# A change to a kernel

A Trainium2 kernel in Tile for eight cores. Each change is traced through the code before it is run; then its result is given, and at the end why.

## The inputs

From the reference program:

~~~python
kernel_name = 'mk_decoder_postln_d1_seqx_r2_06634d'
~~~

The reference program's inputs, by name, type and shape, before any split over the cores:

~~~text
x: bfloat16 [8, 512, 512]
ctx_2048: bfloat16 [8, 512, 1024]
mask_BxS2_fk1: bfloat16 [8, 512]
L0_attn_pos: bfloat16 [1023, 1, 512]
L0_attn_in_proj_weight: bfloat16 [1536, 512]
L0_attn_in_proj_bias: bfloat16 [1536]
L0_attn_pos_proj_weight: bfloat16 [512, 512]
L0_attn_pos_proj_bias: bfloat16 [512]
L0_attn_out_proj_weight: bfloat16 [512, 512]
L0_attn_out_proj_bias: bfloat16 [512]
L0_attn_r_w_bias: bfloat16 [16, 32]
L0_attn_r_r_bias: bfloat16 [16, 32]
L0_xattn_W_src: bfloat16 [1024, 1024]
L0_xattn_b_src: bfloat16 [1024]
L0_xattn_W_tgt: bfloat16 [512, 512]
L0_xattn_b_tgt: bfloat16 [512]
L0_xattn_W_out: bfloat16 [512, 1024]
L0_xattn_b_out: bfloat16 [512]
L0_ffn_w1: bfloat16 [2048, 512]
L0_ffn_b1: bfloat16 [2048]
L0_ffn_w2: bfloat16 [512, 2048]
L0_ffn_b2: bfloat16 [512]
~~~

## The kernel

This version passes the check below.

~~~python
import numpy as np
import ml_dtypes
import concourse.bass as bass
from concourse import mybir
F32 = mybir.dt.float32
BF = mybir.dt.bfloat16
F16 = mybir.dt.float16
ALU = mybir.AluOpType
ACT = mybir.ActivationFunctionType
AX = mybir.AxisListType
ALL8 = ("core_a", "core_b", "hbm")
GROUPS = [list(range(8))]
def input_shard_spec():
    return {
        "x": (None, ALL8, None),
        "ctx_2048": (ALL8, None, None),
        "mask_BxS2_fk1": (ALL8, None),
        "L0_attn_pos_proj_bias": (ALL8,),
        "L0_attn_pos_proj_weight": (ALL8, None),
        "L0_attn_out_proj_weight": (ALL8, None),
        "L0_xattn_W_src": (ALL8, None),
        "L0_xattn_W_tgt": (ALL8, None),
        "L0_xattn_W_out": (ALL8, None),
        "L0_ffn_w1": (ALL8, None),
        "L0_ffn_w2": (None, ALL8),
    }
def _consts():
    bf = ml_dtypes.bfloat16
    ident = np.eye(128, dtype=np.float32).astype(bf)
    rel = np.zeros((128, 4, 4, 4, 8), np.float32)
    for hg in range(4):
        for h4 in range(4):
            for j in range(8):
                rel[hg * 32 + h4 * 8 + j, h4, hg, :, j] = 1.0
    ind = np.zeros((128, 128), np.float32)
    for q in range(128):
        ind[(q % 32) // 8, q] = 1.0
    neg = np.zeros((128, 16, 4, 8), np.float32)
    for p in range(4):
        neg[p] = -1e30
        neg[p, :, p, :] = 0.0
    bm = np.zeros((128, 32), np.float32)
    for h4 in range(4):
        bm[32 * h4 : 32 * h4 + 32, 8 * h4 : 8 * h4 + 8] = 1.0
    bo = np.zeros((128, 4, 8), np.float32)
    for m in range(4):
        bo[0:64, m, 2 * m] = 1.0
        bo[64:128, m, 2 * m + 1] = 1.0
    rest = np.concatenate([ind, bm, rel.reshape(128, 512), neg.reshape(128, 512), bo.reshape(128, 32)], axis=1)
    return ident, rest.astype(bf)
def kernel(tc, ins, outs):
    nc = tc.nc
    out = outs[0]
    c_ident, c_rest = _consts()
    d_ident = nc.inline_tensor(c_ident, name="c_ident")
    d_rest = nc.inline_tensor(c_rest, name="c_rest")
    from contextlib import ExitStack
    with ExitStack() as es:
        P = es.enter_context(tc.sbuf_pool(name="persist", bufs=1))
        W2 = es.enter_context(tc.sbuf_pool(name="work2", bufs=2))
        W4 = es.enter_context(tc.sbuf_pool(name="work4", bufs=4))
        PS = es.enter_context(tc.psum_pool(name="ps", bufs=3))
        PB = es.enter_context(tc.psum_pool(name="pb", bufs=2))
        PT = es.enter_context(tc.psum_pool(name="pt", bufs=1))
        def psb(name="ps"):
            return PS.tile([128, 512], F32, name=name, tag="ps")
        def psc(name="st", dt=F32):
            return PB.tile([128, 2, 512], dt, name=name, tag="st")
        one1 = P.tile([1, 128], BF, name="one1")
        nc.vector.memset(one1[:], 1.0)
        one8 = P.tile([8, 1], BF, name="one8")
        nc.vector.memset(one8[:], 1.0)
        mhalf = P.tile([128, 1], F32, name="mhalf")
        nc.vector.memset(mhalf[:], -0.5)
        warm = P.tile([1, 1], F32, name="warm")
        nc.scalar.activation(warm[:], mhalf[0:1, :], ACT.Exp)
        ident = P.tile([128, 128], BF, name="ident")
        nc.sync.dma_start(out=ident[:], in_=d_ident[:, :])
        xn = P.tile([128, 4, 512], BF, name="xn", tag="t5")
        natI = P.tile([128, 12, 512], BF, name="natI", tag="gA")
        wi = ins["L0_attn_in_proj_weight"]
        def load_i(c):
            nc.sync.dma_start(
                out=natI[:, 4 * c : 4 * c + 4, :],
                in_=wi[512 * c : 512 * c + 512, :].rearrange("(m p) e -> p m e", p=128),
            )
        for i in range(4):
            nc.sync.dma_start(
                out=xn[:, i, :],
                in_=ins["x"][:, 16 * i : 16 * i + 16, :].rearrange("t s e -> s t e"),
            )
        natP = P.tile([64, 512], BF, name="natP", tag="np")
        nc.scalar.dma_start(out=natP[:], in_=ins["L0_attn_pos_proj_weight"][:, :])
        posn = P.tile([16, 512], BF, name="posn")
        nc.scalar.dma_start(out=posn[0:15, :], in_=ins["L0_attn_pos"][0:15, :, :].rearrange("r o e -> r (o e)"))
        load_i(0)
        load_i(1)
        brow = P.tile([64, 128], BF, name="brow")
        def bload(r0, n, src, eng=None):
            (eng or nc.sync).dma_start(out=brow[r0 : r0 + n, :], in_=src.rearrange("(c p) -> c p", p=128))
        bload(0, 8, ins["L0_attn_in_proj_bias"][0:1024], nc.scalar)
        bload(8, 4, ins["L0_attn_r_w_bias"][:, :].rearrange("h d -> (h d)"), nc.scalar)
        bload(12, 4, ins["L0_attn_r_r_bias"][:, :].rearrange("h d -> (h d)"), nc.scalar)
        for k in range(2):
            nc.scalar.dma_start(
                out=brow[16:17, 64 * k : 64 * k + 64],
                in_=ins["L0_attn_pos_proj_bias"][:].rearrange("(o p) -> o p", o=1),
            )
        rows = P.tile([1, 4, 512], BF, name="rows")
        def rload(k, src, eng):
            eng.dma_start(out=rows[:, k, :], in_=src.rearrange("(o p) -> o p", o=1))
        rload(0, ins["L0_attn_in_proj_bias"][1024:1536], nc.scalar)
        natS = P.tile([128, 1024], BF, name="natS", tag="u4")
        nc.sync.dma_start(out=natS[:], in_=ins["L0_xattn_W_src"][:, :])
        load_i(2)
        crest = P.tile([128, 1216], BF, name="crest")
        nc.sync.dma_start(out=crest[:], in_=d_rest[:, :])
        cind = crest[:, 0:128]
        cbm = crest[:, 128:160]
        crel = crest[:, 160:672].rearrange("p (r c) -> p r c", r=4)
        cneg = crest[:, 672:1184]
        cbo = crest[:, 1184:1216].rearrange("p (m h) -> p m h", m=4)
        natW = P.tile([128, 3072], BF, name="natW", tag="t6")
        natC = natW[:, 0:512]
        nc.sync.dma_start(out=natC[0:64, :], in_=ins["L0_attn_out_proj_weight"][:, :])
        nc.sync.dma_start(out=natC[64:128, :], in_=ins["L0_xattn_W_tgt"][:, :])
        ctxn = P.tile([128, 4, 1024], BF, name="ctxn", tag="gC")
        nc.sync.dma_start(out=ctxn[:], in_=ins["ctx_2048"][0, :, :].rearrange("(i p) f -> p i f", p=128))
        natD = natW[:, 512:1024]
        nc.sync.dma_start(out=natD[0:64, :], in_=ins["L0_xattn_W_out"][:, 0:512])
        nc.sync.dma_start(out=natD[64:128, :], in_=ins["L0_xattn_W_out"][:, 512:1024])
        nat1 = natW[:, 1024:2048].rearrange("p (a e) -> p a e", a=2)
        nc.sync.dma_start(out=nat1, in_=ins["L0_ffn_w1"][:, :].rearrange("(a p) e -> p a e", p=128))
        nat2 = natW[:, 2048:3072].rearrange("p (d h) -> p d h", d=4)
        nc.sync.dma_start(out=nat2, in_=ins["L0_ffn_w2"][:, :].rearrange("(d p) h -> p d h", p=128))
        brow2 = P.tile([64, 128], BF, name="brow2")
        def bload2(r0, n, src):
            nc.sync.dma_start(out=brow2[r0 : r0 + n, :], in_=src.rearrange("(c p) -> c p", p=128))
        bload2(0, 4, ins["L0_xattn_b_src"][0:512])
        bload2(4, 4, ins["L0_xattn_b_tgt"][:])
        bload2(8, 16, ins["L0_ffn_b1"][:])
        bload2(24, 4, ins["mask_BxS2_fk1"][0, :])
        rload(1, ins["L0_attn_out_proj_bias"][:], nc.sync)
        rload(2, ins["L0_xattn_b_src"][512:1024], nc.sync)
        rload(3, ins["L0_xattn_b_out"][:], nc.sync)
        maskb = P.tile([128, 512], BF, name="maskb")
        nc.sync.dma_start(out=maskb[:], in_=ins["mask_BxS2_fk1"][0, :].partition_broadcast(128))
        b2b = P.tile([128, 512], BF, name="b2b")
        nc.sync.dma_start(out=b2b[:], in_=ins["L0_ffn_b2"][:].partition_broadcast(128))
        flip = [0]
        def evac(dst, src):
            flip[0] ^= 1
            if flip[0]:
                nc.vector.tensor_copy(dst, src)
            else:
                nc.scalar.copy(dst, src)
        def tp(blocks, kind="tp"):
            pool = {"tp": PT, "st": PB, "ps": PS}[kind]
            t = pool.tile([128, len(blocks), 128], BF, name="t_" + kind, tag=kind)
            for k, b in enumerate(blocks):
                n = b.shape[0]
                nc.tensor.transpose(t[:, k, 0:n], b, ident[0:n, 0:n])
            return t
        wI = P.tile([128, 4, 1536], BF, name="wI", tag="gB")
        xT = P.tile([128, 4, 512], BF, name="xT")
        def in_t(m, kind):
            t = tp([natI[:, m, 128 * e : 128 * e + 128] for e in range(4)], kind)
            evac(wI[:, :, 128 * m : 128 * m + 128], t[:])
        for i in range(4):
            t = tp([xn[:, i, 128 * e : 128 * e + 128] for e in range(4)], ("ps", "st")[i % 2])
            evac(xT[:, :, 128 * i : 128 * i + 128], t[:])
        bt_ps = PT.tile([128, 17], BF, name="bt_ps", tag="tp")
        nc.tensor.transpose(bt_ps[:, 0:17], brow[0:17, :], ident[0:17, 0:17])
        bT = P.tile([128, 17], F32, name="bT")
        nc.vector.tensor_copy(bT[:], bt_ps[:])
        bqw = P.tile([128, 4], F32, name="bqw")
        nc.vector.tensor_tensor(bqw[:], bT[:, 0:4], bT[:, 8:12], ALU.add)
        bqr = P.tile([128, 4], F32, name="bqr")
        nc.vector.tensor_tensor(bqr[:], bT[:, 0:4], bT[:, 12:16], ALU.add)
        for m in range(4):
            in_t(m, ("ps", "st")[m % 2])
        posT = P.tile([128, 4, 16], BF, name="posT")
        t = tp([posn[0:15, 128 * e : 128 * e + 128] for e in range(4)])
        nc.vector.tensor_copy(posT[:, :, 0:15], t[:, :, 0:15])
        sP = P.tile([128, 4, 2, 64], BF, name="sP")
        t = tp([natP[:, 128 * e : 128 * e + 128] for e in range(4)])
        nc.vector.tensor_copy(sP[:, :, 0, :], t[:, :, 0:64])
        nc.scalar.copy(sP[:, :, 1, :], t[:, :, 0:64])
        pps = PS.tile([128, 16], F32, name="pps", tag="ps")
        for e in range(4):
            nc.tensor.matmul(pps[:, 0:15], sP[:, e, :, :].rearrange("p a f -> p (a f)"), posT[:, e, 0:15], start=(e == 0), stop=(e == 3))
        pmine = P.tile([128, 16], BF, name="pmine")
        nc.vector.memset(pmine[:], 0.0)
        nc.vector.tensor_scalar(pmine[:, 0:15], pps[:, 0:15], bT[:, 16:17], None, ALU.add)
        pall = P.tile([128, 8, 16], BF, name="pall")
        with tc.collective(replica_groups=GROUPS, shared_outs=[pall[:]], sems=1) as cc:
            inc = cc.remote_dma_broadcast_einops(pall[:], pmine[:], remote_sem=cc.sems[0], repeat="R p f -> S p R f")
            cc.wait_inc(cc.sems[0], inc, acquire=[pall[:]])
        qq = P.tile([128, 2, 4, 512], BF, name="qq", tag="qq")
        qT = qq[:, 0, :, :]
        qrT = qq[:, 1, :, :]
        kT = P.tile([128, 4, 512], BF, name="kT", tag="t1")
        vS = P.tile([128, 4, 512], BF, name="vS", tag="t2")
        for m in range(4):
            ps = psb()
            for e in range(4):
                nc.tensor.matmul(ps[:], wI[:, e, 128 * m : 128 * m + 128], xT[:, e, :], start=(e == 0), stop=(e == 3))
            nc.scalar.activation(qT[:, m, :], ps[:], ACT.Identity, bias=bqw[:, m : m + 1])
            nc.vector.tensor_scalar(qrT[:, m, :], ps[:], bqr[:, m : m + 1], None, ALU.add)
        sSrc = P.tile([128, 8, 128], BF, name="sSrc", tag="u0")
        sO = P.tile([128, 4, 64], BF, name="sO")
        sT = P.tile([128, 4, 64], BF, name="sT")
        sD = P.tile([128, 4, 128], BF, name="sD", tag="u3")
        s1 = P.tile([128, 4, 256], BF, name="s1", tag="u1")
        s2 = P.tile([128, 2, 512], F16, name="s2", tag="u2")
        wSrc = P.tile([128, 8, 8, 128], BF, name="wSrc", tag="gW")
        wO = P.tile([128, 8, 4, 64], BF, name="wO")
        wT = P.tile([128, 4, 8, 64], BF, name="wT")
        wD = P.tile([128, 8, 4, 128], BF, name="wD")
        w1 = P.tile([128, 8, 4, 256], BF, name="w1")
        w2 = P.tile([128, 8, 2, 512], F16, name="w2")
        t = tp([natS[:, 128 * f : 128 * f + 128] for f in range(8)], "st")
        nc.vector.tensor_copy(sSrc[:, 0:4, :], t[:, 0:4, :])
        nc.scalar.copy(sSrc[:, 4:8, :], t[:, 4:8, :])
        for m in range(4, 8):
            in_t(m, ("ps", "st")[m % 2])
        for m in range(4):
            ps = psb()
            for e in range(4):
                nc.tensor.matmul(ps[:], wI[:, e, 512 + 128 * m : 512 + 128 * m + 128], xT[:, e, :], start=(e == 0), stop=(e == 3))
            nc.scalar.activation(kT[:, m, :], ps[:], ACT.Identity, bias=bT[:, 4 + m : 5 + m])
        t = tp([natC[:, 128 * f : 128 * f + 128] for f in range(4)] + [natD[:, 128 * f : 128 * f + 128] for f in range(4)], "st")
        nc.vector.tensor_copy(sO[:], t[:, 0:4, 0:64])
        nc.vector.tensor_copy(sT[:], t[:, 0:4, 64:128])
        nc.scalar.copy(sD[:], t[:, 4:8, :])
        with tc.collective(
            replica_groups=GROUPS,
            shared_outs=[wSrc[:], wO[:], wT[:], wD[:]],
            sems=4,
        ) as cc:
            sends = [
                (wSrc, sSrc, "R p e f -> S p R e f"),
                (wO, sO, "R p e f -> S p R e f"),
                (wT, sT, "R p e f -> S p e R f"),
                (wD, sD, "R p e f -> S p R e f"),
            ]
            incs = []
            for k, (d, s, pat) in enumerate(sends):
                incs.append(cc.remote_dma_broadcast_einops(d[:], s[:], remote_sem=cc.sems[k], repeat=pat))
            for k, (d, s, pat) in enumerate(sends):
                cc.wait_inc(cc.sems[k], incs[k], acquire=[d[:]])
        bt2 = PT.tile([128, 28], BF, name="bt2", tag="tp")
        nc.tensor.transpose(bt2[:], brow2[0:28, :], ident[0:28, 0:28])
        bU = P.tile([128, 28], F32, name="bU")
        nc.vector.tensor_copy(bU[:], bt2[:])
        maskp = bU[:, 24:28]
        cT = P.tile([128, 8, 512], BF, name="cT", tag="gD")
        for i in range(4):
            t = tp([ctxn[:, i, 128 * f : 128 * f + 128] for f in range(8)], "ps")
            nc.vector.tensor_copy(cT[:, 0:4, 128 * i : 128 * i + 128], t[:, 0:4, :])
            nc.scalar.copy(cT[:, 4:8, 128 * i : 128 * i + 128], t[:, 4:8, :])
        psb15 = P.tile([128, 4, 15], BF, name="psb15")
        pbd = P.tile([128, 8, 4, 4, 8], BF, name="pbd")
        pav = pall[:].rearrange("p (g a) f -> p g a f", a=2)
        for a in range(2):
            nc.vector.tensor_copy(psb15[64 * a : 64 * a + 64, :, :], pav[64 * a : 64 * a + 64, :, a, 0:15])
        for i in range(8):
            nc.vector.tensor_tensor(
                pbd[:, i, :, :, :],
                psb15[:, :, 7 - i : 15 - i].unsqueeze(2).to_broadcast([128, 4, 4, 8]),
                cbm.rearrange("p (h j) -> p h j", h=4).unsqueeze(1).to_broadcast([128, 4, 4, 8]),
                ALU.mult,
            )
        hps = psb("hps")
        hv = hps[:].rearrange("p (s t) -> p t s", t=8)
        for hg in range(4):
            qv = qrT[:, hg, :].rearrange("p (s t) -> p t s", t=8)
            for i in range(8):
                nc.tensor.matmul(
                    hv[32 * hg : 32 * hg + 32, i, :], pbd[:, i, hg, :, :].rearrange("p h j -> p (h j)"), qv[:, i, :], start=True, stop=True
                )
        hsb = P.tile([128, 512], BF, name="hsb")
        nc.vector.tensor_copy(hsb[:], hps[:])
        ctxT = P.tile([128, 4, 512], BF, name="ctxT", tag="t3")
        scale1 = float(1.0 / np.sqrt(32.0))
        pT = P.tile([128, 4, 512], BF, name="pT", tag="t4")
        for rr in range(2):
            st = psc("sps")
            for r in (2 * rr, 2 * rr + 1):
                sp = st[:, r % 2, :]
                nc.tensor.matmul(sp, cind, cneg, start=True, stop=False, skip_group_check=True)
                for i in range(4):
                    nc.tensor.matmul(
                        sp[:, 128 * i : 128 * i + 128], hsb[:, 128 * i : 128 * i + 128], crel[:, r, :],
                        start=False, stop=False, skip_group_check=True,
                    )
                for i in range(4):
                    for hg in range(4):
                        for j in range(4):
                            tok = slice(128 * i + 32 * j, 128 * i + 32 * j + 32)
                            co = 128 * i + 32 * hg
                            nc.tensor.matmul(
                                sp[32 * j : 32 * j + 32, co : co + 32],
                                qT[32 * r : 32 * r + 32, hg, tok], kT[32 * r : 32 * r + 32, hg, tok],
                                start=False, stop=True, skip_group_check=True,
                                tile_position=(32 * r, 32 * j),
                            )
            for r in (2 * rr, 2 * rr + 1):
                s3 = st[:, r % 2, :].rearrange("p (g k) -> p g k", k=32)
                mx = W2.tile([128, 16], F32, name="mx")
                nc.vector.tensor_reduce(mx[:], s3, AX.X, ALU.max)
                d = W4.tile([128, 16, 32], F32, name="dsub", tag="f0")
                nc.vector.tensor_tensor(d[:], s3, mx[:].unsqueeze(2).to_broadcast([128, 16, 32]), ALU.subtract)
                ex = W2.tile([128, 16, 32], F32, name="ex", tag="ex")
                nc.scalar.activation(ex[:], d[:], ACT.Exp, scale=scale1)
                sm = W2.tile([128, 16], F32, name="sm")
                nc.vector.tensor_reduce(sm[:], ex[:], AX.X, ALU.add)
                rs = W2.tile([128, 16], F32, name="rs")
                nc.vector.reciprocal(rs[:], sm[:])
                pn = W4.tile([128, 16, 32], BF, name="pn", tag="h0")
                eng = nc.gpsimd if r < 2 else nc.vector
                eng.tensor_tensor(pn[:], ex[:], rs[:].unsqueeze(2).to_broadcast([128, 16, 32]), ALU.mult)
                nc.vector.transpose(pT[:, r, :], pn[:].rearrange("p g k -> p (g k)"))
        for m in range(8, 12):
            in_t(m, "ps")
        for i in range(4):
            ps = psb()
            nc.tensor.matmul(ps[:], one1[:], rows[:, 0, :], start=True, stop=False)
            for e in range(4):
                nc.tensor.matmul(ps[:], xT[:, e, 128 * i : 128 * i + 128], wI[:, e, 1024:1536], start=False, stop=(e == 3))
            nc.scalar.copy(vS[:, i, :], ps[:])
        KT = P.tile([128, 4, 512], BF, name="KT", tag="KT")
        def k_proj(m):
            ps = psb()
            for f in range(8):
                nc.tensor.matmul(ps[:], wSrc[:, m, f, :], cT[:, f, :], start=(f == 0), stop=(f == 7))
            nc.vector.scalar_tensor_tensor(KT[:, m, :], ps[:], bU[:, m : m + 1], maskb[:], ALU.add, ALU.mult)
        k_proj(0)
        k_proj(1)
        negm = P.tile([128, 512], BF, name="negm")
        nc.vector.tensor_scalar(negm[:], maskb[:], 0.0, -1e30, ALU.is_equal, ALU.mult)
        V = P.tile([128, 4, 8, 65], BF, name="V")
        nc.vector.tensor_scalar(
            V[:, :, :, 64], maskp.unsqueeze(2).to_broadcast([128, 4, 8]), 0.0, None, ALU.not_equal
        )
        def v_proj(i):
            ps = psb()
            nc.tensor.matmul(ps[:], one1[:], rows[:, 2, :], start=True, stop=False)
            for f in range(8):
                nc.tensor.matmul(ps[:], cT[:, f, 128 * i : 128 * i + 128], wSrc[:, 4:8, f, :], start=False, stop=(f == 7))
            nc.scalar.activation(
                V[:, i, :, 0:64], ps[:].rearrange("p (h d) -> p h d", h=8), ACT.Copy, scale=maskp[:, i : i + 1]
            )
        def head_norms(t, name):
            nps = psb()
            for m in range(4):
                sq = W4.tile([128, 512], BF, name="sq", tag="h0")
                nc.gpsimd.tensor_tensor(sq[:], t[:, m, :], t[:, m, :], ALU.mult)
                nc.tensor.matmul(nps[0:8, :], cbo[:, m, :], sq[:], start=(m == 0), stop=(m == 3))
            mxn = P.tile([8, 1], F32, name=name)
            nc.vector.tensor_reduce(mxn[:], nps[0:8, :], AX.X, ALU.max)
            return mxn
        ops = [psc("ops") for _ in range(2)]
        for r in range(4):
            for i in range(4):
                for hg in range(4):
                    for j in range(4):
                        co = 128 * i + 32 * hg
                        ho = 128 * hg + 32 * r
                        nc.tensor.matmul(
                            ops[j // 2][32 * r : 32 * r + 32, j % 2, co : co + 32],
                            vS[32 * j : 32 * j + 32, i, ho : ho + 32],
                            pT[32 * j : 32 * j + 32, r, co : co + 32],
                            start=True, stop=True, skip_group_check=True,
                            tile_position=(32 * j, 32 * r),
                        )
        for j in range(4):
            evac(
                ctxT[:].rearrange("p g (i j q) -> p j i g q", i=4, j=4)[:, j, :, :, :],
                ops[j // 2][:, j % 2, :].rearrange("p (i g q) -> p i g q", i=4, g=4),
            )
        def layernorm(r, dst, act=False):
            st = W4.tile([128, 6], F32, name="st")
            nc.vector.bn_stats(st[:], r)
            mv = W4.tile([128, 2], F32, name="mv")
            nc.vector.bn_aggr(mv[:], st[:])
            rstd = W4.tile([128, 1], F32, name="rstd")
            ve = W4.tile([128, 1], F32, name="ve")
            nc.vector.tensor_scalar(ve[:], mv[:, 1:2], 1e-5, None, ALU.add)
            nc.gpsimd.tensor_tensor(rstd[:], ve[:], mhalf[:], ALU.pow)
            if act:
                nmr = W4.tile([128, 1], F32, name="nmr")
                nc.vector.scalar_tensor_tensor(nmr[:], mv[:, 0:1], -1.0, rstd[:], ALU.mult, ALU.mult)
                nc.scalar.activation(dst, r, ACT.Identity, bias=nmr[:], scale=rstd[:])
            else:
                nc.vector.tensor_scalar(dst, r, mv[:, 0:1], rstd[:], ALU.subtract, ALU.mult)
        sA = P.tile([128, 8, 4, 64], BF, name="sA", tag="t5")
        xA = P.tile([128, 4, 8, 64], BF, name="xA", tag="xA")
        for i in range(4):
            ps = psb()
            nc.tensor.matmul(ps[:], one1[:], rows[:, 1, :], start=True, stop=False, skip_group_check=True)
            for e in range(4):
                nc.tensor.matmul(
                    ps[:, 128 * e : 128 * e + 128], xT[:, e, 128 * i : 128 * i + 128], ident[:],
                    start=False, stop=False, skip_group_check=True,
                )
            for e in range(4):
                nc.tensor.matmul(ps[:], ctxT[:, e, 128 * i : 128 * i + 128], wO[:, :, e, :], start=False, stop=(e == 3), skip_group_check=True)
            if i == 2:
                k_proj(2)
                k_proj(3)
            x1 = W4.tile([128, 512], BF, name="x1", tag="h0")
            layernorm(ps[:], x1[:], act=(i % 2 == 1))
            t = tp([x1[:, 128 * e : 128 * e + 128] for e in range(4)], "st")
            evac(
                sA[:, :, :, 16 * i : 16 * i + 16],
                t[:].rearrange("p e (s t) -> p t e s", t=8),
            )
        for i in range(4):
            v_proj(i)
        with tc.collective(replica_groups=GROUPS, shared_outs=[xA[:]], sems=1) as cc:
            inc = cc.remote_dma_broadcast_einops(xA[:], sA[:], remote_sem=cc.sems[0], rearrange="R p S e f -> S p e R f")
            cc.wait_inc(cc.sems[0], inc, acquire=[xA[:]])
        t = tp([nat1[:, a, 128 * e : 128 * e + 128] for e in range(4) for a in range(2)])
        s1v = s1[:].rearrange("p e (a f) -> p (e a) f", a=2)
        nc.vector.tensor_scalar(s1v[:, 0:4, :], t[:, 0:4, :], 256.0, None, ALU.mult)
        nc.scalar.activation(s1v[:, 4:8, :], t[:, 4:8, :], ACT.Copy, scale=256.0)
        n2 = natW[:, 2048:3072]
        m2 = P.tile([128, 1024], F32, name="m2", tag="t3")
        ss2 = P.tile([128, 1024], F32, name="ss2", tag="t4")
        q2 = P.tile([128, 4, 256], F16, name="q2", tag="u4")
        nc.vector.scalar_tensor_tensor(ss2[:], n2, -1.0, n2, ALU.mult, ALU.max)
        nc.vector.tensor_scalar(m2[:], ss2[:], 1.5 * 2.0**-6, 2.0**28, ALU.max, ALU.mult)
        nc.vector.scalar_tensor_tensor(ss2[:], n2, 256.0, m2[:], ALU.mult, ALU.add)
        nc.vector.tensor_tensor(q2[:].rearrange("p d h -> p (d h)"), m2[:], ss2[:], ALU.subtract)
        ident16 = P.tile([128, 128], F16, name="ident16")
        nc.vector.tensor_copy(ident16[:], ident[:])
        t = PS.tile([128, 8, 128], F16, name="tp2", tag="ps")
        for a in range(2):
            for d in range(4):
                nc.tensor.transpose(t[:, a * 4 + d, :], q2[:, d, 128 * a : 128 * a + 128], ident16[:])
        nc.vector.tensor_copy(s2[:, 0, :], t[:, 0:4, :].rearrange("p a b -> p (a b)"))
        nc.scalar.copy(s2[:, 1, :], t[:, 4:8, :].rearrange("p a b -> p (a b)"))
        with tc.collective(replica_groups=GROUPS, shared_outs=[w1[:], w2[:]], sems=2) as cc:
            incs = [
                cc.remote_dma_broadcast_einops(d[:], sh[:], remote_sem=cc.sems[k], repeat="R p e f -> S p R e f")
                for k, (d, sh) in enumerate(((w1, s1), (w2, s2)))
            ]
            cc.wait_inc(cc.sems[0], incs[0], acquire=[w1[:]])
            cc.wait_inc(cc.sems[1], incs[1], acquire=[w2[:]])
        QT = P.tile([128, 4, 512], BF, name="QT", tag="t6")
        for m in range(4):
            ps = psb()
            for e in range(4):
                nc.tensor.matmul(ps[:], wT[:, e, 2 * m : 2 * m + 2, :].rearrange("p r f -> p (r f)"), xA[:, e, :, :], start=(e == 0), stop=(e == 3))
            nc.vector.scalar_tensor_tensor(QT[:, m, :], ps[:], bU[:, 4 + m : 5 + m], maskb[:], ALU.add, ALU.mult)
        nk = head_norms(KT, "nk")
        nq = head_norms(QT, "nq")
        okh = P.tile([8, 1], BF, name="okh")
        pr = P.tile([8, 1], F32, name="pr")
        nc.vector.tensor_tensor(pr[:], nq[:], nk[:], ALU.mult)
        nc.vector.tensor_scalar(okh[:], pr[:], 230400.0, None, ALU.is_le)
        okp = psb("okp")
        nc.tensor.matmul(okp[0:1, 0:1], okh[:], one8[:], start=True, stop=True)
        oki = P.tile([1, 1], mybir.dt.int32, name="oki")
        nc.vector.tensor_copy(oki[:], okp[0:1, 0:1])
        upd = P.tile([128, 4, 512], BF, name="upd", tag="t2")
        for half in range(2):
            if half == 1:
                okr = nc.values_load(oki[0:1, 0:1], min_val=0, max_val=8)
            for m in range(4):
                pts = []
                for kk in range(2):
                    st = psc()
                    for k in range(2):
                        kt = 2 * kk + k
                        for a in range(2):
                            hp = slice(64 * a, 64 * a + 64)
                            nc.tensor.matmul(
                                st[:, a, 256 * k : 256 * k + 256], KT[hp, m, 128 * kt : 128 * kt + 128],
                                QT[hp, m, 256 * half : 256 * half + 256], start=True, stop=True, skip_group_check=True,
                            )
                    pt = W4.tile([128, 2, 2, 256], BF, name="pt", tag="pt")
                    nc.scalar.activation(pt[:].rearrange("p a k q -> p a (k q)"), st[:], ACT.Exp, scale=0.125)
                    pts.append(pt)
                av = PS.tile([128, 2, 2, 65], F32, name="av", tag="ps")
                first = True
                for kt in range(4):
                    for a in range(2):
                        for q in range(2):
                            nc.tensor.matmul(
                                av[:, a, q, :], pts[kt // 2][:, a, kt % 2, 128 * q : 128 * q + 128], V[:, kt, 2 * m + a, :],
                                start=first, stop=(kt == 3), skip_group_check=True,
                            )
                            first = False
                rs = W2.tile([128, 2, 2], F32, name="rs2")
                nc.vector.reciprocal(rs[:], av[:, :, :, 64])
                nc.vector.tensor_tensor(
                    upd[:, 2 * half : 2 * half + 2, 128 * m : 128 * m + 128].rearrange("p q (a d) -> p a q d", a=2),
                    av[:, :, :, 0:64], rs[:].unsqueeze(3).to_broadcast([128, 2, 2, 64]), ALU.mult,
                )
        with tc.If(okr < 8):
            for i in range(4):
                ups = psb("ups")
                sums = W2.tile([128, 8], F32, name="sums")
                for hh in range(4):
                    ss = psc()
                    pes = []
                    for a in range(2):
                        h = 2 * hh + a
                        hp = slice(64 * a, 64 * a + 64)
                        nc.tensor.matmul(ss[:, a, :], QT[hp, hh, 128 * i : 128 * i + 128], KT[hp, hh, :], start=True, stop=True)
                        sm_ = W4.tile([128, 512], F32, name="smask", tag="f0")
                        nmx = W4.tile([128, 1], F32, name="nmx")
                        nc.vector.tensor_tensor_reduce(
                            sm_[:], ss[:, a, :], negm[:], -0.125, 3e38, ALU.add, ALU.min, nmx[:]
                        )
                        pe = W4.tile([128, 512], BF, name="pe", tag="h0")
                        nc.scalar.activation(pe[:], sm_[:], ACT.Exp, bias=nmx[:], scale=-1.0, accum_out=sums[:, h : h + 1])
                        pes.append(pe)
                    t = tp([pe[:, 128 * k : 128 * k + 128] for pe in pes for k in range(4)])
                    pet = W4.tile([128, 8, 128], BF, name="pet", tag="pt")
                    evac(pet[:], t[:])
                    for a in range(2):
                        h = 2 * hh + a
                        for k in range(4):
                            nc.tensor.matmul(
                                ups[:, 64 * h : 64 * h + 64], pet[:, 4 * a + k, :], V[:, k, h, 0:64],
                                start=(k == 0), stop=(k == 3), skip_group_check=True,
                            )
                rs = W2.tile([128, 8], F32, name="rs3")
                nc.vector.reciprocal(rs[:], sums[:])
                nc.vector.tensor_tensor(
                    upd[:, i, :].rearrange("p (h d) -> p h d", h=8), ups[:].rearrange("p (h d) -> p h d", h=8),
                    rs[:].unsqueeze(2).to_broadcast([128, 8, 64]), ALU.mult,
                )
        updT = P.tile([128, 4, 512], BF, name="updT", tag="t1")
        x2 = P.tile([128, 4, 512], BF, name="x2", tag="t3")
        x2T = P.tile([128, 4, 512], BF, name="x2T", tag="t4")
        for i in range(4):
            t = tp([upd[:, i, 128 * e : 128 * e + 128] for e in range(4)])
            evac(updT[:, :, 128 * i : 128 * i + 128], t[:])
            ps = psb()
            nc.tensor.matmul(ps[:], one1[:], rows[:, 3, :], start=True, stop=False, skip_group_check=True)
            for e in range(4):
                x1t = xA[:, e, 2 * i : 2 * i + 2, :].rearrange("p r f -> p (r f)")
                nc.tensor.matmul(ps[:], x1t, wD[:, :, e, 0:64], start=False, stop=False, skip_group_check=True)
                nc.tensor.matmul(ps[:, 128 * e : 128 * e + 128], x1t, ident[:], start=False, stop=False, skip_group_check=True)
            for e in range(4):
                nc.tensor.matmul(ps[:], updT[:, e, 128 * i : 128 * i + 128], wD[:, :, e, 64:128], start=False, stop=(e == 3), skip_group_check=True)
            layernorm(ps[:], x2[:, i, :], act=True)
            t = tp([x2[:, i, 128 * e : 128 * e + 128] for e in range(4)])
            evac(x2T[:, :, 128 * i : 128 * i + 128], t[:])
        b1a = P.tile([128, 16], F32, name="b1a")
        nc.vector.tensor_scalar(b1a[:], bU[:, 8:24], 256.0, None, ALU.mult)
        b1b = P.tile([128, 16], F32, name="b1b")
        nc.vector.tensor_scalar(b1b[:], bU[:, 8:24], 2.0**28, None, ALU.mult)
        b2q = P.tile([128, 512], F16, name="b2q", tag="np")
        nc.vector.tensor_copy(b2q[:], b2b[:])
        hq = P.tile([128, 16, 512], F16, name="hq", tag="gW")
        for half in range(2):
            tk = slice(256 * half, 256 * half + 256)
            for c4 in range(4):
                st = psc("f1")
                ra = P.tile([128, 2, 512], F32, name=f"ra{c4}", tag=("t5", "t6")[c4 % 2])
                rb = P.tile([128, 2, 512], F32, name=f"rb{c4}", tag=("qq", "KT")[c4 % 2])
                for b in range(4):
                    c = 4 * c4 + b
                    sl = (slice(None), b // 2, slice(256 * (b % 2), 256 * (b % 2) + 256))
                    for e in range(4):
                        nc.tensor.matmul(
                            st[sl], w1[:, c // 2, e, 128 * (c % 2) : 128 * (c % 2) + 128], x2T[:, e, tk],
                            start=(e == 0), stop=(e == 3), skip_group_check=True,
                        )
                    if b % 2:
                        nc.vector.tensor_scalar(ra[sl], st[sl], b1a[:, c : c + 1], 0.0, ALU.add, ALU.max)
                    else:
                        nc.scalar.activation(ra[sl], st[sl], ACT.Relu, bias=b1a[:, c : c + 1])
                    nc.scalar.activation(rb[sl], st[sl], ACT.Relu, bias=b1b[:, c : c + 1], scale=2.0**20)
                nc.vector.scalar_tensor_tensor(ra[:], rb[:], 2.0**22, ra[:], ALU.max, ALU.add)
                nc.vector.scalar_tensor_tensor(
                    hq[:, 4 * c4 : 4 * c4 + 4, tk], rb[:].rearrange("p a (b t) -> p (a b) t", b=2), 2.0**22,
                    ra[:].rearrange("p a (b t) -> p (a b) t", b=2), ALU.max, ALU.subtract,
                )
            for i in (2 * half, 2 * half + 1):
                ps = psb()
                for c in range(16):
                    nc.tensor.matmul(ps[:], hq[:, c, 128 * i : 128 * i + 128], w2[:, c // 2, c % 2, :], start=(c == 0), stop=(c == 15))
                o16 = W4.tile([128, 512], F16, name="o16", tag="h0")
                nc.vector.scalar_tensor_tensor(o16[:], ps[:], 2.0**-16, b2q[:], ALU.mult, ALU.add)
                r3 = W4.tile([128, 512], F32, name="r3", tag="f0")
                nc.vector.tensor_tensor(r3[:], o16[:], x2[:, i, :], ALU.add)
                x3 = P.tile([128, 512], BF, name=f"x3_{i}", tag=f"u{i}")
                layernorm(r3[:], x3[:])
                fin = P.tile([128, 8, 512], BF, name=f"fin{i}", tag=("gA", "gB", "gC", "gD")[i])
                with tc.collective(replica_groups=GROUPS, shared_outs=[fin[:]], sems=1) as cc:
                    inc = cc.remote_dma_broadcast_einops(fin[:], x3[:], remote_sem=cc.sems[0], repeat="R p f -> S p R f")
                    cc.wait_inc(cc.sems[0], inc, acquire=[fin[:]])
                nc.sync.dma_start(out=out[:, 128 * i : 128 * i + 128, :].rearrange("r p f -> p r f"), in_=fin[:])
~~~

## The check

Each version is built for the chip and then run in the instruction-level simulator with its race detector on. The run must end, and the outputs must be finite and agree with the reference within bounds. A version can fail by a data race, a semaphore race, a deadlock, NaN or inf, wrong values, a read of memory that it has not written, or a refusal by the build. The simulator fills memory that was never written with NaN and refuses most reads of bytes that still belong to an earlier tile. Tile gives a tile its slot at its first write; tiles of one tag take their slots in the order in which the code first writes them, while other ready work may be reordered; a deadlock over slots is found when the kernel is built.

## Change 1, to the kernel above

~~~diff
--- before.py
+++ after.py
@@ -80,10 +80,11 @@
         natI = P.tile([128, 12, 512], BF, name="natI", tag="gA")
         wi = ins["L0_attn_in_proj_weight"]
         def load_i(c):
-            nc.sync.dma_start(
-                out=natI[:, 4 * c : 4 * c + 4, :],
-                in_=wi[512 * c : 512 * c + 512, :].rearrange("(m p) e -> p m e", p=128),
-            )
+            for m in (4 * c, 4 * c + 2):
+                nc.sync.dma_start(
+                    out=natI[:, m : m + 2, :],
+                    in_=wi[128 * m : 128 * m + 256, :].rearrange("(m p) e -> p m e", p=128),
+                )
         for i in range(4):
             nc.sync.dma_start(
                 out=xn[:, i, :],
@@ -177,8 +178,21 @@
         nc.vector.tensor_tensor(bqw[:], bT[:, 0:4], bT[:, 8:12], ALU.add)
         bqr = P.tile([128, 4], F32, name="bqr")
         nc.vector.tensor_tensor(bqr[:], bT[:, 0:4], bT[:, 12:16], ALU.add)
+        in_t(0, "ps")
+        in_t(1, "st")
+        qq = P.tile([128, 2, 4, 512], BF, name="qq", tag="qq")
+        qT = qq[:, 0, :, :]
+        qrT = qq[:, 1, :, :]
+        kT = P.tile([128, 4, 512], BF, name="kT", tag="t1")
+        vS = P.tile([128, 4, 512], BF, name="vS", tag="t2")
         for m in range(4):
-            in_t(m, ("ps", "st")[m % 2])
+            if m < 2:
+                in_t(m + 2, "st")
+            ps = psb()
+            for e in range(4):
+                nc.tensor.matmul(ps[:], wI[:, e, 128 * m : 128 * m + 128], xT[:, e, :], start=(e == 0), stop=(e == 3))
+            nc.scalar.activation(qT[:, m, :], ps[:], ACT.Identity, bias=bqw[:, m : m + 1])
+            nc.vector.tensor_scalar(qrT[:, m, :], ps[:], bqr[:, m : m + 1], None, ALU.add)
         posT = P.tile([128, 4, 16], BF, name="posT")
         t = tp([posn[0:15, 128 * e : 128 * e + 128] for e in range(4)])
         nc.vector.tensor_copy(posT[:, :, 0:15], t[:, :, 0:15])
@@ -196,17 +210,6 @@
         with tc.collective(replica_groups=GROUPS, shared_outs=[pall[:]], sems=1) as cc:
             inc = cc.remote_dma_broadcast_einops(pall[:], pmine[:], remote_sem=cc.sems[0], repeat="R p f -> S p R f")
             cc.wait_inc(cc.sems[0], inc, acquire=[pall[:]])
-        qq = P.tile([128, 2, 4, 512], BF, name="qq", tag="qq")
-        qT = qq[:, 0, :, :]
-        qrT = qq[:, 1, :, :]
-        kT = P.tile([128, 4, 512], BF, name="kT", tag="t1")
-        vS = P.tile([128, 4, 512], BF, name="vS", tag="t2")
-        for m in range(4):
-            ps = psb()
-            for e in range(4):
-                nc.tensor.matmul(ps[:], wI[:, e, 128 * m : 128 * m + 128], xT[:, e, :], start=(e == 0), stop=(e == 3))
-            nc.scalar.activation(qT[:, m, :], ps[:], ACT.Identity, bias=bqw[:, m : m + 1])
-            nc.vector.tensor_scalar(qrT[:, m, :], ps[:], bqr[:, m : m + 1], None, ALU.add)
         sSrc = P.tile([128, 8, 128], BF, name="sSrc", tag="u0")
         sO = P.tile([128, 4, 64], BF, name="sO")
         sT = P.tile([128, 4, 64], BF, name="sT")
@@ -249,16 +252,14 @@
                 incs.append(cc.remote_dma_broadcast_einops(d[:], s[:], remote_sem=cc.sems[k], repeat=pat))
             for k, (d, s, pat) in enumerate(sends):
                 cc.wait_inc(cc.sems[k], incs[k], acquire=[d[:]])
-        bt2 = PT.tile([128, 28], BF, name="bt2", tag="tp")
-        nc.tensor.transpose(bt2[:], brow2[0:28, :], ident[0:28, 0:28])
-        bU = P.tile([128, 28], F32, name="bU")
-        nc.vector.tensor_copy(bU[:], bt2[:])
-        maskp = bU[:, 24:28]
-        cT = P.tile([128, 8, 512], BF, name="cT", tag="gD")
+        for m in range(8, 12):
+            in_t(m, "ps")
         for i in range(4):
-            t = tp([ctxn[:, i, 128 * f : 128 * f + 128] for f in range(8)], "ps")
-            nc.vector.tensor_copy(cT[:, 0:4, 128 * i : 128 * i + 128], t[:, 0:4, :])
-            nc.scalar.copy(cT[:, 4:8, 128 * i : 128 * i + 128], t[:, 4:8, :])
+            ps = psb()
+            nc.tensor.matmul(ps[:], one1[:], rows[:, 0, :], start=True, stop=False)
+            for e in range(4):
+                nc.tensor.matmul(ps[:], xT[:, e, 128 * i : 128 * i + 128], wI[:, e, 1024:1536], start=False, stop=(e == 3))
+            nc.scalar.copy(vS[:, i, :], ps[:])
         psb15 = P.tile([128, 4, 15], BF, name="psb15")
         pbd = P.tile([128, 8, 4, 4, 8], BF, name="pbd")
         pav = pall[:].rearrange("p (g a) f -> p g a f", a=2)
@@ -321,14 +322,16 @@
                 eng = nc.gpsimd if r < 2 else nc.vector
                 eng.tensor_tensor(pn[:], ex[:], rs[:].unsqueeze(2).to_broadcast([128, 16, 32]), ALU.mult)
                 nc.vector.transpose(pT[:, r, :], pn[:].rearrange("p g k -> p (g k)"))
-        for m in range(8, 12):
-            in_t(m, "ps")
+        bt2 = PT.tile([128, 28], BF, name="bt2", tag="tp")
+        nc.tensor.transpose(bt2[:], brow2[0:28, :], ident[0:28, 0:28])
+        bU = P.tile([128, 28], F32, name="bU")
+        nc.vector.tensor_copy(bU[:], bt2[:])
+        maskp = bU[:, 24:28]
+        cT = P.tile([128, 8, 512], BF, name="cT", tag="gD")
         for i in range(4):
-            ps = psb()
-            nc.tensor.matmul(ps[:], one1[:], rows[:, 0, :], start=True, stop=False)
-            for e in range(4):
-                nc.tensor.matmul(ps[:], xT[:, e, 128 * i : 128 * i + 128], wI[:, e, 1024:1536], start=False, stop=(e == 3))
-            nc.scalar.copy(vS[:, i, :], ps[:])
+            t = tp([ctxn[:, i, 128 * f : 128 * f + 128] for f in range(8)], "ps")
+            nc.vector.tensor_copy(cT[:, 0:4, 128 * i : 128 * i + 128], t[:, 0:4, :])
+            nc.scalar.copy(cT[:, 4:8, 128 * i : 128 * i + 128], t[:, 4:8, :])
         KT = P.tile([128, 4, 512], BF, name="KT", tag="KT")
         def k_proj(m):
             ps = psb()
@@ -397,7 +400,7 @@
         sA = P.tile([128, 8, 4, 64], BF, name="sA", tag="t5")
         xA = P.tile([128, 4, 8, 64], BF, name="xA", tag="xA")
         for i in range(4):
-            ps = psb()
+            ps = psb() if i < 3 else PT.tile([128, 512], F32, name="o3", tag="tp")
             nc.tensor.matmul(ps[:], one1[:], rows[:, 1, :], start=True, stop=False, skip_group_check=True)
             for e in range(4):
                 nc.tensor.matmul(
@@ -406,9 +409,6 @@
                 )
             for e in range(4):
                 nc.tensor.matmul(ps[:], ctxT[:, e, 128 * i : 128 * i + 128], wO[:, :, e, :], start=False, stop=(e == 3), skip_group_check=True)
-            if i == 2:
-                k_proj(2)
-                k_proj(3)
             x1 = W4.tile([128, 512], BF, name="x1", tag="h0")
             layernorm(ps[:], x1[:], act=(i % 2 == 1))
             t = tp([x1[:, 128 * e : 128 * e + 128] for e in range(4)], "st")
@@ -416,6 +416,8 @@
                 sA[:, :, :, 16 * i : 16 * i + 16],
                 t[:].rearrange("p e (s t) -> p t e s", t=8),
             )
+        k_proj(2)
+        k_proj(3)
         for i in range(4):
             v_proj(i)
         with tc.collective(replica_groups=GROUPS, shared_outs=[xA[:]], sems=1) as cc:
@@ -448,27 +450,29 @@
             ]
             cc.wait_inc(cc.sems[0], incs[0], acquire=[w1[:]])
             cc.wait_inc(cc.sems[1], incs[1], acquire=[w2[:]])
+        nk = head_norms(KT, "nk")
         QT = P.tile([128, 4, 512], BF, name="QT", tag="t6")
-        for m in range(4):
+        def q_proj(m):
             ps = psb()
             for e in range(4):
                 nc.tensor.matmul(ps[:], wT[:, e, 2 * m : 2 * m + 2, :].rearrange("p r f -> p (r f)"), xA[:, e, :, :], start=(e == 0), stop=(e == 3))
             nc.vector.scalar_tensor_tensor(QT[:, m, :], ps[:], bU[:, 4 + m : 5 + m], maskb[:], ALU.add, ALU.mult)
-        nk = head_norms(KT, "nk")
-        nq = head_norms(QT, "nq")
-        okh = P.tile([8, 1], BF, name="okh")
-        pr = P.tile([8, 1], F32, name="pr")
-        nc.vector.tensor_tensor(pr[:], nq[:], nk[:], ALU.mult)
-        nc.vector.tensor_scalar(okh[:], pr[:], 230400.0, None, ALU.is_le)
-        okp = psb("okp")
-        nc.tensor.matmul(okp[0:1, 0:1], okh[:], one8[:], start=True, stop=True)
-        oki = P.tile([1, 1], mybir.dt.int32, name="oki")
-        nc.vector.tensor_copy(oki[:], okp[0:1, 0:1])
         upd = P.tile([128, 4, 512], BF, name="upd", tag="t2")
         for half in range(2):
             if half == 1:
+                nq = head_norms(QT, "nq")
+                okh = P.tile([8, 1], BF, name="okh")
+                pr = P.tile([8, 1], F32, name="pr")
+                nc.vector.tensor_tensor(pr[:], nq[:], nk[:], ALU.mult)
+                nc.vector.tensor_scalar(okh[:], pr[:], 230400.0, None, ALU.is_le)
+                okp = psb("okp")
+                nc.tensor.matmul(okp[0:1, 0:1], okh[:], one8[:], start=True, stop=True)
+                oki = P.tile([1, 1], mybir.dt.int32, name="oki")
+                nc.vector.tensor_copy(oki[:], okp[0:1, 0:1])
                 okr = nc.values_load(oki[0:1, 0:1], min_val=0, max_val=8)
             for m in range(4):
+                if half == 0:
+                    q_proj(m)
                 pts = []
                 for kk in range(2):
                     st = psc()
@@ -483,7 +487,7 @@
                     pt = W4.tile([128, 2, 2, 256], BF, name="pt", tag="pt")
                     nc.scalar.activation(pt[:].rearrange("p a k q -> p a (k q)"), st[:], ACT.Exp, scale=0.125)
                     pts.append(pt)
-                av = PS.tile([128, 2, 2, 65], F32, name="av", tag="ps")
+                av = PT.tile([128, 2, 2, 65], F32, name="av", tag="tp")
                 first = True
                 for kt in range(4):
                     for a in range(2):
@@ -499,9 +503,18 @@
                     upd[:, 2 * half : 2 * half + 2, 128 * m : 128 * m + 128].rearrange("p q (a d) -> p a q d", a=2),
                     av[:, :, :, 0:64], rs[:].unsqueeze(3).to_broadcast([128, 2, 2, 64]), ALU.mult,
                 )
-        with tc.If(okr < 8):
+        def out_x1(i):
+            ps = psb("wo")
+            nc.tensor.matmul(ps[:], one1[:], rows[:, 3, :], start=True, stop=False, skip_group_check=True)
+            for e in range(4):
+                x1t = xA[:, e, 2 * i : 2 * i + 2, :].rearrange("p r f -> p (r f)")
+                nc.tensor.matmul(ps[:], x1t, wD[:, :, e, 0:64], start=False, stop=False, skip_group_check=True)
+                nc.tensor.matmul(ps[:, 128 * e : 128 * e + 128], x1t, ident[:], start=False, stop=False, skip_group_check=True)
+            return ps
+        wos = [out_x1(0), out_x1(1)]
+        with tc.If(okr < 8, preferred_fallthrough_block=False):
+            ups = psb("ups")
             for i in range(4):
-                ups = psb("ups")
                 sums = W2.tile([128, 8], F32, name="sums")
                 for hh in range(4):
                     ss = psc()
@@ -538,14 +551,9 @@
         x2 = P.tile([128, 4, 512], BF, name="x2", tag="t3")
         x2T = P.tile([128, 4, 512], BF, name="x2T", tag="t4")
         for i in range(4):
-            t = tp([upd[:, i, 128 * e : 128 * e + 128] for e in range(4)])
+            t = tp([upd[:, i, 128 * e : 128 * e + 128] for e in range(4)], "st")
             evac(updT[:, :, 128 * i : 128 * i + 128], t[:])
-            ps = psb()
-            nc.tensor.matmul(ps[:], one1[:], rows[:, 3, :], start=True, stop=False, skip_group_check=True)
-            for e in range(4):
-                x1t = xA[:, e, 2 * i : 2 * i + 2, :].rearrange("p r f -> p (r f)")
-                nc.tensor.matmul(ps[:], x1t, wD[:, :, e, 0:64], start=False, stop=False, skip_group_check=True)
-                nc.tensor.matmul(ps[:, 128 * e : 128 * e + 128], x1t, ident[:], start=False, stop=False, skip_group_check=True)
+            ps = wos[i] if i < 2 else out_x1(i)
             for e in range(4):
                 nc.tensor.matmul(ps[:], updT[:, e, 128 * i : 128 * i + 128], wD[:, :, e, 64:128], start=False, stop=(e == 3), skip_group_check=True)
             layernorm(ps[:], x2[:, i, :], act=True)
~~~

### Trace

1. Hunks in order.
 - `load_i` makes two 256-row DMAs per call instead of one of 512 (natI).
 - The q projection moves up, interleaved with `in_t(2)` and `in_t(3)`. The qq, kT and vS names move with it (tags qq, t1, t2; PSUM tags ps and st).
 - Natural-layout transposes 8..11 and the vS projection move before psb15. The bt2/bU/maskp/cT block moves after the softmax.
 - The fourth attention-output accumulator becomes `o3` in PT, tag tp. `k_proj(2)` and `k_proj(3)` move after that loop.
 - `nk` moves before QT. `q_proj(m)` goes inside half 0, and the nq/okh/okp/oki chain inside half 1. `av` moves from PS to PT.
 - `out_x1(0)` and `out_x1(1)` are issued before the If and held in PS. `ups` becomes one tile, the If gains a keyword, and the upd transposes use tag st.

2. `load_i` indices. For c=0, m takes 0 and 2: rows 0..255 go to blocks 0,1 and rows 256..511 to blocks 2,3. For c=2, m takes 8 and 10: rows 1024..1279 and 1280..1535 go to blocks 8..11. Each slice is two blocks and 256 rows, so the shapes agree and every natI block is still written once.

3. Does the moved q projection read weights not yet transposed? Trip m=0 reads wI columns 0..127, written by `in_t(0, "ps")`. Trip m=1 reads 128..255 from `in_t(1, "st")`. Trip m=2 reads what `in_t(2)` wrote on trip 0, and m=3 what `in_t(3)` wrote on trip 1. xT is filled by the preceding four-trip loop, and bqw and bqr stand directly above. Every writer precedes its reader in the code, so Tile records the dependencies.

4. PSUM use there. ps has 3 one-bank slots, st has 2 two-bank slots and tp has 1 bank: 3 + 4 + 1 = 8, the whole of PSUM, and no pool grew. Each projection tile is evacuated by an activation and a `tensor_scalar` on the same trip, so ps slots rotate without holding one another. The two readers of one bank are on ScalarE and VectorE, which the Trainium skill says collide if simultaneous; Tile serializes two engines on a same-bank pair within a tensor.

5. Moved vS. It needs wI columns 1024..1535, from `for m in range(8, 12): in_t(m, "ps")` just above. It also needs rows[0] (loaded early), one1 and xT. vS itself is now named before use. The t2 tag still sees vS first and upd much later, after the `ops` matmuls that read vS. `kT` in t1 likewise precedes `updT`.

6. Moved bU and cT: is there a reader before the new position? In the printed code, bU is read by `k_proj`, QT, `maskp`'s readers (the `V[:, :, :, 64]` fill and v_proj), b1a and b1b, and cT by `k_proj` and `v_proj`. The blocks between the old and new places (psb15, pbd, hps, softmax) use pall, cbm, qrT, hsb, qT, kT, crel, cneg: none uses bU or cT. `k_proj(0)` comes right after the new cT loop. Nothing reads early.

7. ps and tp slot order over this stretch: in_t 8..11, vS ps, hps, then cT transposes, each consumed before it matters to another. hps depends on pall from the collective, and that collective depends only on pmine, not on a later ps tile. bt2 in tp follows the natP transposes, already evacuated. No cycle forms.

8. `o3`. [128,512] F32 is 2048 bytes, one bank, which is what a tp slot holds (its largest transpose is 8 × 128 × 2 = 2048 bytes). Its first matmul has `start=True` over all 512 columns and 128 partitions, so bits left by earlier users are cleared. Its transposes go to "st", not "tp", so the trip does not need a second tp slot while holding the first. The next tp user is the nat1 transpose, which waits only for layernorm on o3. The two `ops` tiles hold both st slots until the `evac` calls, which come before this loop.

9. `k_proj(2)` and `k_proj(3)` now come after the loop. v_proj does not read KT, `head_norms(KT, "nk")` comes later, and so do the scores. All four KT rows are written before any read.

10. `q_proj` in half 0. Trip m writes QT[:, m, all 512] before the scores with `QT[hp, m, 0:256]`. On m=3 the last row is written. Half 1 begins with `head_norms(QT, "nq")`, when all four rows have writers. QT shares t6 with natW, whose last reads (nat1 transposes and n2 into ss2) stand above it. In half 1 okh, oki and `okr` are still set before `tc.If(okr < 8`. The load waits on oki, whose chain uses only earlier work, so there is no loop through the If.

11. `av` in tp: 260 floats, 1040 bytes. Only the first matmul has `start`, with M=128, so it clears the whole bank on all four quadrants; the other three column groups overwrite and then accumulate. That is the legal idiom in the Trainium skill on PSUM accumulation. One slot serializes av of m and m+1, and release needs only reciprocal and the multiply, neither of which waits for a later av.

12. Could the held tiles starve ps? wos[0] and wos[1] take two of three slots after okp is consumed. Inside the If only `ups` uses ps; `ss` uses st and the transposes use tp. So `ups` gets the third slot. After the If, trip 0 transposes in st, finishes wos[0], runs layernorm and transposes in tp; trip 1 likewise. `out_x1(2)` then needs a slot, and the ups, wos[0] and wos[1] users are all earlier. No wait points forward.

13. Are the held partial sums disturbed? wos accumulates onto its own bank; `ups` start flags clear the third bank only. In wos the opening `rows[:, 3, :]` matmul sets every column, then x1 and ident add, and updT adds after the If with `start=False`. The sum is the same set of terms as before. rows, xA and wD are complete before these calls.

14. One `ups` for four trips. Trip i+1's first matmul overwrites what trip i's `tensor_tensor` reads. It is the same tile, so Tile tracks the write-after-read. Heads are closed one after another (k=0..3), so each start clears bits only of finished columns, not data.

15. The keyword `preferred_fallthrough_block=False`: its definition is not printed, so no verdict rests on it. upd transposes in "st" use [128,4,128] BF, the same form as in the x1 loop. No new SBUF tile exists and the SBUF total is unchanged.

16. Weighing. The riskiest new access is the pair of ps slots held across the If. It is closed by the single `ups = psb("ups")` above the loop, with every other PSUM tile there in st or tp. Next is `q_proj` inside half 0, closed by its call at the top of the trip. No ordering, slot or value fault was found; the forecast is that the version passes.

Verdict before the run: it passes the check (chance of passing: 86 in 100).

### Result

The version passed the check.

## Why change 1 passed

A near version deadlocked:

~~~text
concourse.bass_interp.DeadlockException: Deadlock detected!
Tile ups_1735 (needed by I-1734, BassTileConditionalBlock from kernel.py::515) is waiting for a slot of tag 'ps' of pool 'ps' (bufs=3); only 2 of that tag's slots are held (by wo_1714, wo_1724), but this control-flow block can't start until as many are free as its body uses.
If the tiles on a line above must be live at the same time, raise bufs= for their tag or give some of them another tag.
Core 0, ins I-2271, InstMatmult from kernel.py::163 deadlocked waiting for instruction I-1867, InstTensorTensor from kernel.py::546 to complete in instruction I-2271
[cut]
~~~

From that version to this one:

~~~diff
--- before.py
+++ after.py
@@ -514,6 +514,6 @@
         wos = [out_x1(0), out_x1(1)]
         with tc.If(okr < 8, preferred_fallthrough_block=False):
+            ups = psb("ups")
             for i in range(4):
-                ups = psb("ups")
                 sums = W2.tile([128, 8], F32, name="sums")
                 for hh in range(4):
~~~

The weakest place is the start of the conditional block. `wos = [out_x1(0), out_x1(1)]` leaves two of the three slots of tag `ps` held, because both accumulators are finished only after the block, by the `wD[:, :, e, 64:128]` matmuls.

The message gives the deciding rule for tag `ps` here: this control-flow block cannot start until as many slots of that tag are free as its body uses. In the near version `ups = psb("ups")` sat inside `for i in range(4)`, so the body made four `ups` tiles, which could use all three slots in rotation. One free slot was not enough, with the other two held by `wo_1714` and `wo_1724`. Those holders are read only after the block, so nothing could free them and the build found the cycle.

Here `ups = psb("ups")` stands once above the loop, so the body needs exactly the third slot. The other PSUM tiles in the block use tags `st` and `tp`. The four trips share one tile, and Tile orders the next trip's first write after the previous trip's `tensor_tensor` read.

The kernel before change 1 also made `ups` inside the loop, but it held no `ps` accumulator across `tc.If`: its `ps = psb()` with `rows[:, 3, :]` came after the block.

On a chip. No chip run of this version is shown, and a pass in the simulator leaves that open.

The trace in hindsight. Step 12 decided it: two held slots, one `ups`, and every other PSUM tile of the block in `st` or `tp`. It reached the right line by counting slots. It did not state that this block needs as many `ps` slots free before starting as its body uses, which is what makes `ups` inside the loop fatal; the near version's message supplies that rule. Step 14 closes the reuse of one tile over four trips.

Step 15 left open the undefined keyword `preferred_fallthrough_block=False` and rested nothing on it; the run shows that the build accepts it.

To carry over. When accumulators are moved ahead of a conditional block and finished after it, add the slots they hold to the slots that the block's body uses of the same tag, counting each tile made in a loop inside the body up to `bufs`, and compare the sum with `bufs`.
